# A change to a kernel

A Trainium2 kernel in raw Bass. Each change is traced through the code before it is run; then its result is given, and at the end why.

## The inputs

From the reference program:

~~~python
kernel_name = 'mk_gps_d1_gnn_r8_d6d706'
~~~

The reference program's inputs, by name, type and shape:

~~~text
x: float32 [1250, 512]
src: int32 [21250]
dst: int32 [21250]
L0_gnn_W_l: float32 [512, 512]
L0_gnn_b_l: float32 [512]
L0_gnn_W_r: float32 [512, 512]
L0_gnn_gamma: float32 [512]
L0_gnn_beta: float32 [512]
L0_mix_qkv_weight: float32 [1536, 512]
L0_mix_proj_weight: float32 [512, 512]
L0_mix_proj_bias: float32 [512]
L0_ffn_Wq: float32 [2048, 512]
L0_ffn_bq: float32 [2048]
L0_ffn_ln_g: float32 [256]
L0_ffn_ln_b: float32 [256]
L0_ffn_keys0: float32 [256, 128]
L0_ffn_keys1: float32 [256, 128]
L0_ffn_expert_down: float32 [65536, 512]
L0_ffn_expert_up: float32 [65536, 512]
~~~

## The kernel

This version passes the check below. Parts that the changes do not touch are left out, as marked.

~~~python
from contextlib import ExitStack
import concourse.bass as bass
from concourse import mybir
def build(nc, x, src, dst, W_l, b_l, W_r, gamma, beta, qkv_w, proj_w, proj_b,
          Wq, bq, ln_g, ln_b, keys0, keys1, e_down, e_up, out):
    dt = mybir.dt
    F32, F16, BF16, I32, U32, I16 = dt.float32, dt.float16, dt.bfloat16, dt.int32, dt.uint32, dt.int16
    ALU = mybir.AluOpType
    ACT = mybir.ActivationFunctionType
    AX = mybir.AxisListType
    ds = bass.ds
    N, D = x.shape
    T = 125
    NT = N // T
    KC = D // 128
    E = src.shape[0]
    NC = E // T
    CH = NC // 2
    AB = 418
    AW = 3 * AB
    EPS = 1e-5
    EPS_DEN = 1e-15
    H, QD = 8, 256
    TK = 16
    NK = keys0.shape[0]
    ROWS = [TK // (i + 1) for i in range(TK)]
    OFF = [sum(ROWS[:i]) for i in range(TK)]
    C = sum(ROWS)
    PAIRS = ((0, 1), (1, 2), (2, 3), (3, 4), (4, 5), (5, 8), (8, 16))
    GC = 4
    GROUPS_MAX = -(-NC // GC)
    RING = 2
    LO, HI = 64, 8
    TP = 126
    CODE = 512
    WSCALE = 1024.0
    LOWEST = -3.0e38
    LEAST_NORM = 1e-12
    ctx = ExitStack()
    with ctx:
        def sb(name, shape, dtype=F32):
            return ctx.enter_context(nc.sbuf_tensor(name, shape, dtype))
        def sem(name):
            return ctx.enter_context(nc.semaphore(name))
        ps = ctx.enter_context(nc.psum_tensor("ps", [128, 8, 512], F32))
# ... lines 46 to 48 left out
        projT = sb("projT", [128, KC, D])
# ... lines 50 to 53 left out
        P = arena[0:T, 0:5120].rearrange("p (t d) -> p t d", d=D)
        R = arena[0:T, 5120:10240].rearrange("p (t d) -> p t d", d=D)
        qT = arena[:, 10240:15240].rearrange("p (g n) -> p g n", n=N)
# ... lines 57 to 59 left out
        kS = arena[0:T, 20360:20872]
        vS = arena[0:T, 20872:21384]
        bl_bc = arena[0:T, 21384:21896]
        pb_bc = arena[0:T, 21896:22408]
        Mb = arena[:, 22408:22920].rearrange("p (g c) -> p g c", g=4)
        Kb = arena[:, 22920:23432].rearrange("p (g c) -> p g c", g=4)
# ... lines 66 to 107 left out
        AT = side[0:T, 2 * AW:2 * AW + NT * T].rearrange("p (s t) -> p s t", s=NT)
# ... lines 109 to 124 left out
        den = xnT[:, 0, :, :]
        pin = xnT[:, 1, :, :]
# ... lines 127 to 143 left out
        GT = hT1[:, :, :]
# ... lines 145 to 150 left out
        norms = ps[0:T, 6, 488:504]
        scores_seen, sums_open, kv_closed, gelu_open, bq_split, Wq_centered, ssq_ready = map(
            sem, "scores_seen sums_open kv_closed gelu_open bq_split Wq_centered ssq_ready".split())
        kss_ready, krs_ready, var1_ready, rstd1_ready, yvar_ready, yrstd_ready, qvar_ready, qrstd_ready, nvar_ready, \
            nrstd_ready = map(sem, ("kss_ready krs_ready var1_ready rstd1_ready yvar_ready yrstd_ready qvar_ready "
                                    "qrstd_ready nvar_ready nrstd_ready").split())
        x_loaded, edges_loaded, small_loaded, keys_loaded, up_loaded, bq_loaded = map(
            sem, "x_loaded edges_loaded small_loaded keys_loaded up_loaded bq_loaded".split())
        stage_loaded = [sem(f"stage_loaded{b}") for b in range(5)]
        pool_step, consts_ready, pad_ready, iotas_ready = map(sem, "pool_step consts_ready pad_ready iotas_ready".split())
        prep_tr, prep_act, prep_dve = map(sem, "prep_tr prep_act prep_dve".split())
        edge_cast, edge_tr, ecol_ready, ends_ready, ends_tr, bounds_ready, window_ready, window_tr, ends_out, x0_loaded = map(
            sem, "edge_cast edge_tr ecol_ready ends_ready ends_tr bounds_ready window_ready window_tr ends_out "
                 "x0_loaded".split())
        keys_normed, keys_tr, knT_ready, bq_ready = map(sem, "keys_normed keys_tr knT_ready bq_ready".split())
        dve_step = sem("dve_step")
        xn_ready, xh_ready, xs_ready, xnT_ps, hT_ps, xnT_ready, hT_ready = map(
            sem, "xn_ready xh_ready xs_ready xnT_ps hT_ps xnT_ready hT_ready".split())
        mm_ready, p_out, r_out, k_out, v_out, q_out, kv_done = map(
            sem, "mm_ready p_out r_out k_out v_out q_out kv_done".split())
        attn_ready = sem("attn_ready")
        onehots_free, onehots_ready, A_ready, A_out, AT_ps, AT_act, agg_ready, nd_ready, den_out, pin_ready, \
            proj_ready, x1_ready, mean_out, proj_out, degree_ready, pads_ready = map(sem, (
                "onehots_free onehots_ready A_ready A_out AT_ps AT_act agg_ready nd_ready den_out pin_ready "
                "proj_ready x1_ready mean_out proj_out degree_ready pads_ready").split())
        y_ready, yT_ps, yT_ready, inner_ps, gelu_ready, q_ps, qstat_ready, qh_ready, tr_ps, vT_ready, v2_ready, \
            nrm_ps, nrm_out, s_ps, sc_ready, topk_done = map(sem, (
                "y_ready yT_ps yT_ready inner_ps gelu_ready q_ps qstat_ready qh_ready tr_ps vT_ready v2_ready nrm_ps "
                "nrm_out s_ps sc_ready topk_done").split())
        topif_ready, ci_ready, cirep_ready, exp_in, exp_out, w_ready, wT_ps, wh_ready, onehot3, W_ps, W0_ready, \
            G_ready, out_ps, res_ready, stored, back_done = map(sem, (
                "topif_ready ci_ready cirep_ready exp_in exp_out w_ready wT_ps wh_ready onehot3 W_ps W0_ready G_ready "
                "out_ps res_ready stored back_done").split())
        def rows(w, g):
            return w[512 * g:512 * (g + 1), :].rearrange("(o p) d -> p o d", p=128)
        GROUPS = [(rows(qkv_w, g), qkvT[:, :, 512 * g:512 * (g + 1)]) for g in range(3)]
        GROUPS += [(rows(W_l, 0), WlT), (rows(W_r, 0), WrT), (rows(proj_w, 0), projT)]
        EARLY = len(GROUPS)
        GROUPS += [(rows(Wq, g), WqT[:, :, 512 * g:512 * (g + 1)]) for g in range(4)]
        GROUPS += [(rows(e_down, 0), downT)]
        PREP_BANK = [0, 1, 3, 4]
        BUFFERS = [stage[:, 0, :, :], stage[:, 1, :, :], arena[:, 10240:12288].rearrange("p (o d) -> p o d", o=4),
                   arena[:, 12288:14336].rearrange("p (o d) -> p o d", o=4),
                   side[:, 0:2048].rearrange("p (o d) -> p o d", o=4)]
        BUFFER_OF = [0, 1, 2, 3, 0, 1, 0, 1, 4, 0, 1]
        def loads(g):
            return BUFFER_OF[:g + 1].count(BUFFER_OF[g])
        FROM_ONE = [
# ... lines 199 to 203 left out
        def iterations(eng, prologue, iteration):
            prologue()
            iteration(0, None, 1, 2)
            with eng.Fori(1, NT - 2) as i:
                iteration(i, i - 1, i + 1, i + 2)
            iteration(NT - 2, NT - 3, NT - 1, None)
            iteration(NT - 1, NT - 2, None, None)
        def tiles(eng, iteration, last):
            iteration(0, None, None)
            iteration(1, 0, None)
            with eng.Fori(2, NT) as m:
                iteration(m, m - 1, m - 2)
            last()
# ... lines 217 to 223 left out
            def load(g):
                if loads(g) > 1:
                    before = max(e for e in range(g) if BUFFER_OF[e] == BUFFER_OF[g])
                    sp.wait_ge(prep_tr, 4 * (before + 1))
                b = BUFFER_OF[g]
                sp.dma_start(BUFFERS[b], GROUPS[g][0]).then_inc(stage_loaded[b], 16)
# ... lines 230 to 248 left out
        def _(pool):
            steps = [0]
            def step(ins):
                steps[0] += 1
                ins.then_inc(pool_step, 1)
                pool.wait_ge(pool_step, steps[0])
            def iota(ap, pattern, base=0, per_partition=0):
                step(nc.gpsimd.iota(ap, pattern=pattern, base=base, channel_multiplier=per_partition,
                                    allow_small_or_imprecise_dtypes=True))
# ... lines 258 to 271 left out
            def rsqrt(ap, ready):
                nc.gpsimd.tensor_tensor(ap, ap, minus_half[0:ap.shape[0], 0:ap.shape[1]], ALU.pow).then_inc(ready, 1)
            pool.wait_ge(small_loaded, 16 * 6)
            def iteration1(i):
                for u in range(2):
                    pool.wait_ge(var1_ready, i * 2 + (u + 1))
                    rsqrt(rs[:, u:u + 1], rstd1_ready)
                pool.wait_ge(xn_ready, i + 1)
                pool.sem_inc(sums_open, 1)
                nc.gpsimd.tensor_tensor(xs[:, ds(i, 1), :], xs[:, ds(i, 1), :], xn.unsqueeze(1), ALU.add)\
                    .then_inc(pad_ready, 1)
                pool.wait_ge(pad_ready, i + 1)
                pool.sem_inc(sums_open, 1)
                nc.gpsimd.tensor_tensor(xs[:, ds(i, 1), :], xs[:, ds(i, 1), :], pb_bc.unsqueeze(1), ALU.add)\
                    .then_inc(xs_ready, 1)
# ... lines 287 to 295 left out
            def stats(n, j):
                a = slice(2 * j, 2 * j + 2)
                pool.wait_ge(ssq_ready, n * 8 + (2 * j + 2))
                pool.sem_inc(sums_open, 1)
                nc.gpsimd.tensor_scalar(rs[:, a], ssq[:, a], EPS, None, ALU.add).then_inc(qvar_ready, 1)
                pool.wait_ge(qvar_ready, n * 4 + (j + 1))
                rsqrt(rs[:, a], qstat_ready)
            def squares(n, j):
                pool.wait_ge(vT_ready, n * 4 + (j + 2))
                pool.wait_ge(nrm_ps, n * 4 + (j + 1))
                nc.gpsimd.tensor_tensor(v2, vT, vT, ALU.mult).then_inc(v2_ready, 1)
            def inverse_norms(n):
                pool.wait_ge(nvar_ready, n + 1)
                rsqrt(nrm[:, :], nrstd_ready)
            def index_sums(i):
                pool.wait_ge(topif_ready, i + 1)
                a, b = topif[:, 0, :, :], topif[:, 1, :, :]
                for i0, i1 in PAIRS:
                    n, m = ROWS[i0], i1 - i0
                    o = ci[:, :, OFF[i0]:OFF[i0] + m * n].rearrange("p h (i j) -> p h i j", j=n)
                    last = nc.gpsimd.tensor_tensor(
                        o, a[:, :, i0:i1].unsqueeze(3).to_broadcast([T, H, m, n]),
                        b[:, :, 0:n].unsqueeze(2).to_broadcast([T, H, m, n]), ALU.add)
                last.then_inc(ci_ready, 1)
            def prologue():
                stats(0, 0)
                stats(0, 1)
                squares(0, 0)
                stats(0, 2)
                squares(0, 1)
                stats(0, 3)
                squares(0, 2)
                squares(0, 3)
                inverse_norms(0)
            def iteration(i, p, n, n2):
                if n is not None:
                    stats(n, 0)
                    stats(n, 1)
                    squares(n, 0)
                    stats(n, 2)
                    squares(n, 1)
                index_sums(i)
                if n is not None:
                    stats(n, 3)
                    squares(n, 2)
                    squares(n, 3)
                    inverse_norms(n)
            iterations(pool, prologue, iteration)
        @block.scalar
        def _(act):
            for dst_ap, src_ap in ((cols[:, 0:4], gamma.rearrange("(c p) -> p c", p=128)),
# ... lines 347 to 356 left out
            def prep(g):
                for o in (1, 3):
                    act.wait_ge(prep_tr, 4 * g + o + 1)
                    nc.scalar.activation(GROUPS[g][1][:, :, 128 * o:128 * o + 128],
                                         ps[:, PREP_BANK[o], :].rearrange("p (k q) -> p k q", k=KC), ACT.Copy)\
                        .then_inc(prep_act, 1)
# ... lines 363 to 365 left out
            def transposed(i, u):
                act.wait_ge(hT_ps, i + 2)
                for k in range(KC):
                    nc.scalar.activation(hT[u][:, k, :], ps[:, 1, T * k:T * k + T], ACT.Identity,
                                         scale=gcol[:, k:k + 1], bias=bcol[:, k:k + 1])\
                        .then_inc(hT_ready, 1)
            def iteration1(i, u, more=True):
                act.wait_ge(mm_ready, i * 5 + 1)
                nc.scalar.activation(P[:, ds(i, 1), :], ps[0:T, 2:3, :], ACT.Copy).then_inc(p_out, 1)
                act.wait_ge(mm_ready, i * 5 + 3)
                act.wait_ge(kv_done, i + 1)
                nc.scalar.activation(kS, ps[0:T, 4, :], ACT.Relu).then_inc(k_out, 1)
                if more:
                    transposed(i + 1, 1 - u)
                act.wait_ge(mm_ready, i * 5 + 5)
                nc.scalar.activation(qT[:, :, ds(i * T, T)],
                                     ps[:, 3, 0:4 * T].rearrange("p (g t) -> p g t", g=4), ACT.Relu)\
                    .then_inc(q_out, 1)
            transposed(0, 0)
            with act.Fori(0, NT // 2 - 1) as i2:
                for u in range(2):
                    iteration1(i2 * 2 + u, u)
            iteration1(NT - 2, 0)
            iteration1(NT - 1, 1, False)
            for g in range(EARLY, len(GROUPS)):
                prep(g)
            def mean_and_projection(p):
                act.wait_ge(agg_ready, p + 2)
                act.wait_ge(degree_ready, p + 2)
                act.wait_ge(x1_ready, p + 1)
                nc.scalar.activation(meanS, ps[0:T, 7, :], ACT.Identity, scale=cnt[:, 1:2]).then_inc(mean_out, 1)
                act.wait_ge(proj_ready, p + 2)
                nc.scalar.activation(projS, ps[0:T, 5, :], ACT.Copy).then_inc(proj_out, 1)
            def counts_out(m, b):
                act.wait_ge(AT_ps, m * 3 + (b + 2))
                n = min(4, NT - 4 * b)
                nc.scalar.activation(AT[:, 4 * b:4 * b + n, :],
                                     ps[0:T, 3 + b % 2, 0:n * T].rearrange("p (s t) -> p s t", s=n), ACT.Copy)\
                    .then_inc(AT_act, 1)
            def iteration2(m, p, q):
                act.wait_ge(A_ready, m + 1)
                act.wait_ge(AT_ps, m * 3 + 1)
                act.wait_ge(degree_ready, m + 1)
                nc.scalar.activation(As[:, :].rearrange("p (b a) -> p b a", b=3), ps[0:T, 0:3, 0:AB], ACT.Copy,
                                     accum_out=cnt[:, 0:1]).then_inc(A_out, 1)
                if p is not None:
                    mean_and_projection(p)
                counts_out(m, 0)
                counts_out(m, 1)
                act.wait_ge(nd_ready, m + 1)
                act.wait_ge(pin_ready, m + 1)
                nc.scalar.activation(den, ps[:, 6, 0:4 * T].rearrange("p (g t) -> p g t", g=4), ACT.Copy,
                                     bias=EPS_DEN).then_inc(den_out, 1)
                counts_out(m, 2)
            tiles(act, iteration2, lambda: mean_and_projection(NT - 1))
            def queries_in(n):
                act.wait_ge(yT_ps, n + 1)
                nc.scalar.activation(yT, ps[:, 2, 0:4 * T].rearrange("p (k t) -> p k t", k=KC), ACT.Copy)\
                    .then_inc(yT_ready, 1)
            def square(n, j):
                act.wait_ge(q_ps, n * 4 + (j + 1))
                for h in (2 * j, 2 * j + 1):
                    nc.scalar.activation(qh[:, QD * h:QD * h + QD], ps[0:T, j % 2, QD * (h % 2):QD * (h % 2) + QD],
                                         ACT.Square, scale=QD ** -0.5, accum_out=ssq[:, h:h + 1])\
                        .then_inc(ssq_ready, 1)
            def normalize(n, j):
                act.wait_ge(qstat_ready, n * 4 + (j + 1))
                for h in (2 * j, 2 * j + 1):
                    nc.scalar.activation(qh[:, QD * h:QD * h + QD], ps[0:T, j % 2, QD * (h % 2):QD * (h % 2) + QD],
                                         ACT.Identity, scale=rs[:, h:h + 1]).then_inc(qh_ready, 1)
            def affine(n, j):
                act.wait_ge(tr_ps, n * 4 + (j + 1))
                act.wait_ge(s_ps, n * 8 + (2 * j + 1))
                act.wait_ge(v2_ready, n * 4 + (j + 1))
                for f in range(2):
                    last = nc.scalar.activation(
                        vT[:, f, :, :], ps[:, 2, 2 * T * f:2 * T * f + 2 * T].rearrange("p (h t) -> p h t", h=2),
                        ACT.Identity, scale=lgc[:, f:f + 1], bias=lbc[:, f:f + 1])
                last.then_inc(vT_ready, 1)
            def scores_out(n, j, cur):
                for h in (2 * j, 2 * j + 1):
                    if cur is not None:
                        act.wait_ge(topk_done, cur * 8 + (h + 1))
                    act.wait_ge(s_ps, n * 8 + (h + 2))
                    nc.scalar.activation(sc[:, h, :, :],
                                         ps[0:T, 3 + h % 2, :].rearrange("p (f e) -> p f e", f=2), ACT.Copy)\
                        .then_inc(sc_ready, 1)
            def activate(n, p):
                if p is not None:
                    act.wait_ge(G_ready, n)
                act.wait_ge(inner_ps, n + 1)
                act.sem_inc(gelu_open, 1)
                nc.scalar.activation(gelu2[:, ds(n % 2, 1), :], ps[:, 7:8, 0:4 * T], ACT.Gelu)\
                    .then_inc(gelu_ready, 1)
            def spread_codes(i, q):
                if q == 0:
                    act.wait_ge(ci_ready, i + 1)
                a = slice(2 * q, 2 * q + 2)
                nc.scalar.activation(cirep[:, a, :, :], ci[:, a, :].unsqueeze(3).to_broadcast([T, 2, C, TK]), ACT.Copy)\
                    .then_inc(cirep_ready, 1)
            def expert_weights_out(p):
                for b in range(2):
                    act.wait_ge(W_ps, p * 2 + (b + 1))
                    c = min(64, T - 64 * b)
                    nc.scalar.activation(W0[:, 64 * b:64 * b + c, :],
                                         ps[:, 5 + b, 0:8 * c].rearrange("p (t j) -> p t j", j=8)[:, :, 0:4],
                                         ACT.Copy, scale=1.0 / WSCALE).then_inc(W0_ready, 1)
            def finish(p):
                act.wait_ge(out_ps, p + 1)
                act.wait_ge(stored, p * 16 + 1)
                nc.scalar.activation(res[:, :], ps[0:T, 7, :], ACT.Copy).then_inc(res_ready, 1)
            def exponentials(i):
                act.wait_ge(exp_in, i + 1)
                nc.scalar.activation(fs[:, :, :], fs[:, :, :], ACT.Exp).then_inc(exp_out, 1)
            def scores(n, cur, p):
                affine(n, 0)
                scores_out(n, 0, cur)
                square(n, 2)
                affine(n, 1)
                normalize(n, 2)
                if p is not None:
                    finish(p)
                scores_out(n, 1, cur)
                square(n, 3)
                affine(n, 2)
                if cur is not None:
                    spread_codes(cur, 0)
                    spread_codes(cur, 1)
                normalize(n, 3)
                if cur is not None:
                    spread_codes(cur, 2)
                    spread_codes(cur, 3)
                scores_out(n, 2, cur)
                affine(n, 3)
                activate(n, p)
                if cur is not None:
                    exponentials(cur)
                scores_out(n, 3, cur)
            def prologue():
                queries_in(0)
                square(0, 0)
                square(0, 1)
                normalize(0, 0)
                normalize(0, 1)
                scores(0, None, None)
                queries_in(1)
                square(1, 0)
                square(1, 1)
            def iteration(i, p, n, n2):
# ... lines 515 to 531 left out
                act.wait_ge(wT_ps, i + 1)
                nc.scalar.activation(wh16[:, 0:T], ps[:, 7, 0:T], ACT.Copy, scale=WSCALE).then_inc(wh_ready, 1)
                if n2 is not None:
                    square(n2, 0)
# ... lines 536 to 540 left out
        def _(dve):
            def prep(g):
                for o in (0, 2):
                    dve.wait_ge(prep_tr, 4 * g + o + 1)
                    nc.vector.tensor_copy(GROUPS[g][1][:, :, 128 * o:128 * o + 128],
                                          ps[:, PREP_BANK[o], :].rearrange("p (k q) -> p k q", k=KC))\
                        .then_inc(prep_dve, 1)
            steps = [0]
            def step(ins):
                steps[0] += 1
                ins.then_inc(dve_step, 1)
                dve.wait_ge(dve_step, steps[0])
            def clear_steps(n):
                dve.wait_ge(dve_step, n)
                dve.sem_clear(dve_step)
# ... lines 556 to 562 left out
            nc.vector.tensor_copy(ecol[:, 0:2 * NC], ps[0:T, 7, 0:2 * NC])\
                .then_inc(ecol_ready, 1)
            nc.vector.memset(ecol[:, 2 * NC:2 * NC + GC - 1], -1.0).then_inc(pads_ready, 1)
            dve.wait_ge(ends_tr, 1)
            nc.vector.tensor_copy(ends_row, ps[0:NT, 6, 0:2 * NC].rearrange("p (s c) -> p s c", s=2))\
# ... lines 568 to 572 left out
            def both_norms(i):
# ... lines 574 to 583 left out
                nc.vector.tensor_scalar(xn, xs[:, ds(i, 1), :].rearrange("p a d -> p (a d)"), mv[:, 0, 0:1],
                                        rs[:, 0:1], ALU.subtract, ALU.mult).then_inc(xn_ready, 1)
                dve.wait_ge(xn_ready, i + 1)
                nc.vector.bn_stats(bn[:, 1, :], xn).then_inc(dve_step, 1)
# ... lines 588 to 597 left out
            def transposed(i, u):
                dve.wait_ge(xnT_ps, i + 2)
                nc.vector.tensor_copy(xnT[:, u, :, :], ps[:, 0, 0:4 * T].rearrange("p (k t) -> p k t", k=KC))\
                    .then_inc(xnT_ready, 1)
            def iteration1(i, u, more=True):
                if more:
                    both_norms(i + 1)
                dve.wait_ge(mm_ready, i * 5 + 2)
                nc.vector.tensor_tensor(R[:, ds(i, 1), :], ps[0:T, 3:4, :], bl_bc.unsqueeze(1), ALU.add)\
                    .then_inc(r_out, 1)
                dve.wait_ge(kv_done, i + 1)
                if more:
                    transposed(i + 1, 1 - u)
                dve.wait_ge(mm_ready, i * 5 + 4)
                nc.vector.tensor_copy(vS, ps[0:T, 2, :]).then_inc(v_out, 1)
            dve.wait_ge(x0_loaded, 16)
            both_norms(0)
# ... lines 615 to 629 left out
            nc.vector.tensor_tensor(keysN[:, :, :], keys_raw[:, :, :], kss[:, :].unsqueeze(2).to_broadcast([128, 4, 128]),
                                    ALU.mult).then_inc(keys_normed, 1)
            dve.wait_ge(ends_out, 1)
            nc.vector.tensor_scalar(ov, ends_row[:, 1, :], tile_lo, None, ALU.is_ge)
# ... lines 634 to 654 left out
            dve.wait_ge(keys_tr, 1)
            nc.vector.tensor_copy(knT[:, :, :], ps[:, 7, :].rearrange("p (f e) -> p f e", f=2)).then_inc(knT_ready, 1)
            dve.wait_ge(kv_closed, 1)
            nc.vector.tensor_tensor(Mb[:, :, :], ps[:, 5, :].rearrange("p (g c) -> p g c", g=4),
# ... lines 659 to 678 left out
            dve.wait_ge(p_out, NT)
            dve.wait_ge(pads_ready, 1)
            def onehots(m):
                first = dve.value_load(bounds[0:1, 0, ds(m, 1)], min_val=0, max_val=NC)
                groups = dve.value_load(bounds[0:1, 1, ds(m, 1)], min_val=0, max_val=GROUPS_MAX)
                before = dve.value_load(bounds[0:1, 2, ds(m, 1)], min_val=0, max_val=GROUPS_MAX * NT)
                with dve.Fori(0, groups) as n:
                    k = before + n
                    slot = k % RING
                    dve.wait_ge(onehots_free, k + 1)
                    for u in range(GC):
                        nc.vector.tensor_scalar(S1[:, ds(slot, 1), u, :].rearrange("p a n -> p (a n)"), iotaN[0:T, :],
                                                ecol[:, ds(first + n * GC + u, 1)], None, ALU.is_equal)
                        last = nc.vector.tensor_scalar(D1[:, ds(slot, 1), u, 0:T].rearrange("p a n -> p (a n)"),
                                                       iotaN[0:T, ds(m * T, T)], ecol[:, ds(first + n * GC + (u + NC), 1)],
                                                       None, ALU.is_equal)
                    last.then_inc(onehots_ready, 1)
            def attend(p):
                dve.wait_ge(A_out, p + 2)
                dve.wait_ge(mean_out, p + 1)
                nc.vector.tensor_scalar(cnt[:, 1:2], cnt[:, 0:1], 1.0, None, ALU.max).then_inc(dve_step, 1)
                dve.wait_ge(dve_step, 1)
                nc.vector.reciprocal(cnt[:, 1:2], cnt[:, 1:2]).then_inc(degree_ready, 1)
                dve.wait_ge(den_out, p + 1)
                nc.vector.reciprocal(den, den).then_inc(dve_step, 1)
                dve.wait_ge(dve_step, 2)
                nc.vector.tensor_tensor(pin, ps[:, 5, 0:4 * T].rearrange("p (g t) -> p g t", g=4), den, ALU.mult)\
                    .then_inc(pin_ready, 1)
            def sum_up(q, k=2):
                dve.wait_ge(mean_out, q + 2)
                nc.vector.tensor_tensor(gnn[:, :].unsqueeze(1), meanS.unsqueeze(1), R[:, ds(q, 1), :], ALU.add)\
                    .then_inc(dve_step, 1)
                dve.wait_ge(dve_step, k + 1)
                nc.vector.scalar_tensor_tensor(out=gnn[:, :].unsqueeze(1), in0=gnn[:, :].unsqueeze(1), scalar=0.0,
                                               in1=xs[:, ds(q, 1), :], op0=ALU.max, op1=ALU.add).then_inc(dve_step, 1)
                dve.wait_ge(dve_step, k + 2)
                dve.wait_ge(proj_out, q + 2)
                nc.vector.tensor_tensor(xs[:, ds(q, 1), :], gnn[:, :].unsqueeze(1), projS.unsqueeze(1), ALU.add)\
                    .then_inc(x1_ready, 1)
                dve.wait_ge(x1_ready, q + 2)
                dve.sem_inc(scores_seen, 1)
                nc.vector.bn_stats(bn[:, 0, :], xs[:, ds(q, 1), :].rearrange("p a d -> p (a d)")).then_inc(dve_step, 1)
                dve.wait_ge(dve_step, k + 3)
                nc.vector.bn_aggr(mv[:, 0, :], bn[:, 0, :]).then_inc(dve_step, 1)
                dve.wait_ge(dve_step, k + 4)
                nc.vector.tensor_scalar(x1rstd[:, ds(q, 1)], mv[:, 0, 1:2], EPS, None, ALU.add)
                nc.vector.tensor_copy(x1mean[:, ds(q, 1)], mv[:, 0, 0:1]).then_inc(yvar_ready, 1)
            def iteration2(m, p, q):
                onehots(m)
                if p is not None:
                    attend(p)
                if q is not None:
                    sum_up(q)
                if p is not None and q is None:
                    dve.wait_ge(prep_act, 2 * len(GROUPS))
                    dve.wait_ge(prep_dve, 2 * len(GROUPS))
                    nc.vector.tensor_reduce(wmean[:, :, :], WqT.rearrange("p k (h e) -> p k h e", h=H), AX.X, ALU.add)\
                        .then_inc(dve_step, 1)
                    dve.wait_ge(dve_step, 3)
                    nc.vector.tensor_scalar(wmean[:, :, :], wmean[:, :, :], 1.0 / QD, None, ALU.mult)\
                        .then_inc(dve_step, 1)
                    clear_steps(4)
                elif p is not None:
                    clear_steps(6)
            def center_weights(ks):
                w = WqT.rearrange("p k (h e) -> p k h e", h=H)
                for k in ks:
                    last = nc.vector.tensor_tensor(w[:, k, :, :], w[:, k, :, :],
                                                   wmean[:, k, :].unsqueeze(2).to_broadcast([128, H, QD]), ALU.subtract)
                last.then_inc(Wq_centered, 1)
            def norm_x1(n, first=False):
                if not first:
                    dve.wait_ge(yT_ps, n)
                nc.vector.tensor_scalar(y, xs[:, ds(n, 1), :].rearrange("p a d -> p (a d)"), x1mean[:, ds(n, 1)],
                                        x1rstd[:, ds(n, 1)], ALU.subtract, ALU.mult).then_inc(y_ready, 1)
            def last_tiles():
                sum_up(NT - 2, 0)
                clear_steps(4)
                center_weights((0, 1))
                attend(NT - 1)
                clear_steps(2)
                center_weights((2, 3))
                dve.wait_ge(yrstd_ready, 1)
                norm_x1(0, True)
                sum_up(NT - 1, 0)
                clear_steps(4)
            tiles(dve, iteration2, last_tiles)
            count = [0]
            def done(ins):
                count[0] += 1
                ins.then_inc(dve_step, 1)
                return count[0]
            def need(k):
                dve.wait_ge(dve_step, k)
# ... lines 773 to 787 left out
            def sort_scores(i, h):
                dve.wait_ge(sc_ready, i * H + (h + 2))
                dve.sem_inc(scores_seen, 1)
                two_rounds([(sc[:, h, f, :], sc2[:, f, :], top[:, f, h, :], topi[:, f, h, :]) for f in range(2)])\
                    .then_inc(topk_done, 1)
            def norms_out(n):
                dve.wait_ge(nrm_ps, n * 4 + 5)
                nc.vector.tensor_scalar(nrm[:, :], norms, LEAST_NORM ** 2, None, ALU.max).then_inc(nvar_ready, 1)
            def pair_and_weigh(i, n, n2):
# ... lines 797 to 843 left out
                nc.vector.tensor_tensor(fs, fs, esum[:, :].unsqueeze(2).to_broadcast([T, H, TK]),
                                        ALU.mult).then_inc(w_ready, 1)
                if n is not None:
                    norms_out(n)
# ... lines 848 to 872 left out
            def apply_weights(p):
# ... lines 874 to 882 left out
                nc.vector.tensor_tensor(GT, W0.rearrange("p t j -> p j t"),
                                        gelu2[:, ds(p % 2, 1), :].rearrange("p a (j t) -> p (a j) t", t=T),
                                        ALU.mult).then_inc(G_ready, 1)
            def prologue():
                done(nc.vector.tensor_copy(iotaL, iotaN[:, 0:LO].unsqueeze(2).to_broadcast([128, LO, TP])))
# ... lines 888 to 902 left out
            def iteration(i, p, n, n2):
                for h in range(1, H):
                    if p is not None:
                        sort_scores(i, h)
                    if p is not None and h == 4:
                        apply_weights(p)
                pair_and_weigh(i, n, n2)
                clear_steps(count[0])
                count[0] = 0
# ... lines 912 to 914 left out
        def _(pe):
            def prep(g):
                b = BUFFER_OF[g]
                pe.wait_ge(stage_loaded[b], 16 * loads(g))
                for o in range(4):
                    if g > 0:
                        pe.wait_ge(prep_act if o % 2 else prep_dve, 2 * g + o // 2 - 1)
                    for k in range(KC):
                        last = nc.tensor.transpose(ps[:, PREP_BANK[o], 128 * k:128 * k + 128],
                                                   BUFFERS[b][:, o, 128 * k:128 * k + 128], ident[:, :])
                    last.then_inc(prep_tr, 1)
# ... lines 926 to 955 left out
            def product(bank, lhs, w):
                for k in range(KC):
                    last = nc.tensor.matmul(ps[0:T, bank, :], lhs[:, k, :], w[:, k, :],
                                            start=(k == 0), stop=(k == KC - 1))
                last.then_inc(mm_ready, 1)
            def iteration1(i, u, more=True):
                pe.wait_ge(hT_ready, i * 4 + 5)
                pe.wait_ge(v_out, i + 1)
                product(2, hT[u], WlT)
                pe.wait_ge(q_out, i + 1)
                product(3, hT[u], WrT)
                pe.wait_ge(xnT_ready, i + 2)
                pe.wait_ge(k_out, i + 1)
                product(4, xnT[:, u, :, :], qkvT[:, :, 512:1024])
                if more:
                    transposes(i + 1)
                pe.wait_ge(p_out, i + 1)
                product(2, xnT[:, u, :, :], qkvT[:, :, 1024:1536])
                pe.wait_ge(r_out, i + 1)
                for g in range(4):
                    for k in range(KC):
                        last = nc.tensor.matmul(ps[:, 3, T * g:T * g + T], qkvT[:, k, 128 * g:128 * g + 128],
                                                xnT[:, u, k, :], start=(k == 0), stop=(k == KC - 1))
                last.then_inc(mm_ready, 1)
                pe.wait_ge(k_out, i + 2)
                pe.wait_ge(v_out, i + 2)
                for g in range(4):
                    c = slice(128 * g, 128 * g + 128)
                    nc.tensor.matmul(ps[:, 5, c], kS[:, c], vS[:, c], start=False, stop=False,
                                     skip_group_check=True)
                    last = nc.tensor.matmul(ps[:, 6, g:g + 1], kS[:, c], ones[0:T, :], start=False, stop=False,
                                            skip_group_check=True)
                last.then_inc(kv_done, 1)
            transposes(0)
            with pe.Fori(0, NT // 2 - 1) as i2:
                for u in range(2):
                    iteration1(i2 * 2 + u, u)
            iteration1(NT - 2, 0)
            iteration1(NT - 1, 1, False)
            pe.wait_ge(keys_normed, 1)
            pe.wait_ge(ecol_ready, 1)
# ... lines 997 to 1002 left out
            last.then_inc(window_tr, 1)
            nc.tensor.matmul(ps[:, 5, :], zero16[:, 0:128], zero16[:, :], start=False, stop=True)
            nc.tensor.matmul(ps[:, 6, 0:4], zero16[:, 0:128], zero16[:, 0:4], start=False, stop=True).then_inc(kv_closed, 1)
            pe.wait_ge(q_out, NT + 1)
            pe.wait_ge(k_out, NT + 1)
            for g in range(EARLY, len(GROUPS)):
                prep(g)
            pe.wait_ge(attn_ready, 2)
            pe.wait_ge(prep_act, 2 * len(GROUPS))
            pe.wait_ge(prep_dve, 2 * len(GROUPS))
            pe.wait_ge(q_out, NT + 1)
            pe.wait_ge(bounds_ready, 1)
            pe.sem_inc(onehots_free, RING)
            def counts(m):
                pe.wait_ge(A_out, m + 1)
                for b in range(3):
                    nc.tensor.matmul(ps[0:T, b, 0:AB], zero16[0:1, 0:T], zero16[0:1, 0:AB], start=True, stop=False)
                groups = pe.value_load(bounds[0:1, 1, ds(m, 1)], min_val=0, max_val=GROUPS_MAX)
                before = pe.value_load(bounds[0:1, 2, ds(m, 1)], min_val=0, max_val=GROUPS_MAX * NT)
                with pe.Fori(0, groups) as n:
                    k = before + n
                    slot = k % RING
                    pe.wait_ge(onehots_ready, k + 1)
                    for u in range(GC):
                        d_ap = D1[:, ds(slot, 1), u, 0:T].rearrange("p a n -> p (a n)")
                        for b in range(3):
                            last = nc.tensor.matmul(ps[0:T, b, 0:AB], d_ap,
                                                    S1[:, ds(slot, 1), u, AB * b:AB * b + AB].rearrange("p a n -> p (a n)"),
                                                    start=False, stop=False, skip_group_check=True)
                    last.then_inc(onehots_free, 1)
                for b in range(3):
                    last = nc.tensor.matmul(ps[0:T, b, 0:AB], zero16[0:1, 0:T], zero16[0:1, 0:AB], start=False, stop=True)
                last.then_inc(A_ready, 1)
            def aggregate(p):
                pe.wait_ge(AT_act, p * 3 + 4)
                pe.wait_ge(mean_out, p + 1)
                for s in range(NT):
                    last = nc.tensor.matmul(ps[0:T, 7, :], AT[:, s, :], P[:, s, :], start=(s == 0),
                                            stop=(s == NT - 1))
                last.then_inc(agg_ready, 1)
            def project(p):
                pe.wait_ge(pin_ready, p + 2)
                for g in range(4):
                    last = nc.tensor.matmul(ps[0:T, 5, :], pin[:, g, :], projT[:, g, :], start=(g == 0),
                                            stop=(g == 3))
                last.then_inc(proj_ready, 1)
            def transpose_counts(m, b):
                if b == 0:
                    pe.wait_ge(A_out, m + 2)
                    pe.wait_ge(AT_act, m * 3 + 1)
                elif b == 2:
                    pe.wait_ge(AT_act, m * 3 + 2)
                for s in range(4 * b, min(4 * b + 4, NT)):
                    last = nc.tensor.transpose(ps[0:T, 3 + b % 2, T * (s % 4):T * (s % 4) + T],
                                               As[:, T * s:T * s + T], ident[0:T, 0:T])
                last.then_inc(AT_ps, 1)
            def attention(m):
                pe.wait_ge(proj_out, m + 1)
                for g in range(4):
                    q_ap = qT[:, g, ds(m * T, T)]
                    nc.tensor.matmul(ps[:, 5, T * g:T * g + T], Mb[:, g, :], q_ap, start=True, stop=True)
                    last = nc.tensor.matmul(ps[:, 6, T * g:T * g + T], Kb[:, g, :], q_ap, start=True, stop=True)
                last.then_inc(nd_ready, 1)
            def iteration2(m, p, q):
                counts(m)
                if p is not None:
                    aggregate(p)
                    project(p)
                transpose_counts(m, 0)
                transpose_counts(m, 1)
                attention(m)
                transpose_counts(m, 2)
            def last_tile():
                aggregate(NT - 1)
                project(NT - 1)
            tiles(pe, iteration2, last_tile)
            pe.wait_ge(knT_ready, 1)
            pe.wait_ge(bq_ready, 48)
            pe.wait_ge(Wq_centered, 1)
            pe.wait_ge(up_loaded, 16)
            def queries(n, j):
                pe.wait_ge(qh_ready, n * 8 + max(2 * j - 2, 0) + 1)
                for k in range(KC):
                    nc.tensor.matmul(ps[0:T, j % 2, :], yT[:, k, :], WqT[:, k, 512 * j:512 * j + 512],
                                     start=(k == 0), stop=False)
                nc.tensor.matmul(ps[0:T, j % 2, :], onesb[:, :], bq3[:, 512 * j:512 * j + 512], start=False,
                                 stop=True).then_inc(q_ps, 1)
            def transpose_y(n):
                pe.wait_ge(y_ready, n + 1)
                pe.wait_ge(vT_ready, n * 4 + 1)
                for k in range(KC):
                    last = nc.tensor.transpose(ps[:, 2, T * k:T * k + T], y[:, 128 * k:128 * k + 128],
                                               ident[0:T, 0:T])
                last.then_inc(yT_ps, 1)
            def head(n):
                pe.wait_ge(yT_ready, n + 1)
                queries(n, 0)
                queries(n, 1)
            def transpose_queries(n, j):
                pe.wait_ge(qh_ready, n * 8 + (2 * j + 3))
                pe.wait_ge(vT_ready, n * 4 + (j + 1))
                for f in range(2):
                    for h in range(2):
                        c0 = QD * (2 * j + h) + 128 * f
                        last = nc.tensor.transpose(ps[:, 2, T * (2 * f + h):T * (2 * f + h) + T],
                                                   qh[:, c0:c0 + 128], ident[0:T, 0:T])
                last.then_inc(tr_ps, 1)
            def scores(n, j):
                pe.wait_ge(vT_ready, n * 4 + (j + 2))
                for h in range(2):
                    hh = 2 * j + h
                    pe.wait_ge(sc_ready, n * 8 + (max(hh - 1, 0) + 1))
                    for f in range(2):
                        last = nc.tensor.matmul(ps[0:T, 3 + h, NK * f:NK * f + NK], vT[:, f, h, :], knT[:, f, :],
                                                start=True, stop=True)
                    last.then_inc(s_ps, 1)
            def query_norms(n, j):
                pe.wait_ge(v2_ready, n * 4 + (j + 2))
                for h in range(2):
                    for f in range(2):
                        c = H * f + 2 * j + h
                        last = nc.tensor.matmul(norms[:, c:c + 1], v2[:, f, h, :], ones[:, :], start=True,
                                                stop=True)
                last.then_inc(nrm_ps, 1)
            def inner(n, cur, p):
                if p is not None:
                    pe.wait_ge(res_ready, n)
                elif cur is not None:
                    pe.wait_ge(gelu_ready, n)
                for b in range(4):
                    for k in range(KC):
                        last = nc.tensor.matmul(ps[:, 7, T * b:T * b + T], downT[:, k, 128 * b:128 * b + 128],
                                                yT[:, k, :], start=(k == 0), stop=(k == KC - 1))
                last.then_inc(inner_ps, 1)
            def body(n, cur, p):
                transpose_queries(n, 0)
                queries(n, 2)
# ... lines 1140 to 1158 left out
            def expert_weights(p):
                pe.wait_ge(onehot3, p * 2 + 1)
                pe.wait_ge(G_ready, p + 1)
                for t in range(T):
                    if t == 64:
                        pe.wait_ge(onehot3, p * 2 + 2)
                    for g in range(2):
                        last = nc.tensor.matmul(ps[64 * g:64 * g + 64, 5 + t // 64, 8 * (t % 64):8 * (t % 64) + 8],
                                                Lh[:, :, t], Hh[:, 0:2, g:HI:2, t], start=True, stop=True)
                    if t == 63 or t == T - 1:
                        last.then_inc(W_ps, 1)
            def output(p):
                pe.wait_ge(G_ready, p + 2)
                for j in range(4):
                    nc.tensor.matmul(ps[0:T, 7, :], GT[:, j, :], up[:, j, :], start=(j == 0), stop=False)
                nc.tensor.matmul(ps[0:T, 7, :], ident[0:T, 0:T], xs[:, ds(p, 1), :].rearrange("p a d -> p (a d)"),
                                 start=False, stop=True).then_inc(out_ps, 1)
            def prologue():
                transpose_y(0)
                head(0)
                body(0, None, None)
                transpose_y(1)
                head(1)
# ... lines 1182 to 1203 left out
_INS = ["x", "src", "dst", "L0_gnn_W_l", "L0_gnn_b_l", "L0_gnn_W_r", "L0_gnn_gamma", "L0_gnn_beta",
        "L0_mix_qkv_weight", "L0_mix_proj_weight", "L0_mix_proj_bias", "L0_ffn_Wq", "L0_ffn_bq", "L0_ffn_ln_g",
        "L0_ffn_ln_b", "L0_ffn_keys0", "L0_ffn_keys1", "L0_ffn_expert_down", "L0_ffn_expert_up"]
def kernel(**inputs):
# ... lines 1208 to 1213 left out
    for name in _INS:
        a = _np.ascontiguousarray(inputs[name])
        arrays[f"in_{name}"] = a
        args.append(nc.dram_tensor(f"in_{name}", a.shape, _mybir.dt.from_np(a.dtype), kind="ExternalInput").ap())
    args.append(nc.dram_tensor("out", inputs["x"].shape, _mybir.dt.float32, kind="ExternalOutput").ap())
# ... lines 1219 to 1222 left out
~~~

## The check

Each version is built for the chip and then run in the instruction-level simulator with its race detector on. The run must end, and the outputs must be finite and agree with the reference within bounds. A version can fail by a data race, a semaphore race, a deadlock, NaN or inf, wrong values, a read of memory that it has not written, or a refusal by the build. The simulator fills memory that was never written with NaN and refuses most reads of bytes that still belong to an earlier tile.

## Change 1, to the kernel above

~~~diff
--- before.py
+++ after.py
@@ -169,10 +169,12 @@
         mm_ready, p_out, r_out, k_out, v_out, q_out, kv_done = map(
             sem, "mm_ready p_out r_out k_out v_out q_out kv_done".split())
         attn_ready = sem("attn_ready")
-        onehots_free, onehots_ready, A_ready, A_out, AT_ps, AT_act, agg_ready, nd_ready, den_out, pin_ready, \
-            proj_ready, x1_ready, mean_out, proj_out, degree_ready, pads_ready = map(sem, (
-                "onehots_free onehots_ready A_ready A_out AT_ps AT_act agg_ready nd_ready den_out pin_ready "
-                "proj_ready x1_ready mean_out proj_out degree_ready pads_ready").split())
+        onehots_free, onehots_ready, A_ready, A_out, AT_ps, AT_act, agg_ready, den_ps, den_out, pin_ready, \
+            proj_ready, x1_ready, mean_out, proj_out, degree_ready, pads_ready, mixed_ps, \
+            mixed_ready = map(sem, (
+                "onehots_free onehots_ready A_ready A_out AT_ps AT_act agg_ready den_ps den_out pin_ready "
+                "proj_ready x1_ready mean_out proj_out degree_ready pads_ready mixed_ps "
+                "mixed_ready").split())
         y_ready, yT_ps, yT_ready, inner_ps, gelu_ready, q_ps, qstat_ready, qh_ready, tr_ps, vT_ready, v2_ready, \
             nrm_ps, nrm_out, s_ps, sc_ready, topk_done = map(sem, (
                 "y_ready yT_ps yT_ready inner_ps gelu_ready q_ps qstat_ready qh_ready tr_ps vT_ready v2_ready nrm_ps "
@@ -389,6 +391,8 @@
             iteration1(NT - 1, 1, False)
             for g in range(EARLY, len(GROUPS)):
                 prep(g)
+            act.wait_ge(mixed_ps, 1)
+            nc.scalar.activation(projT[:, :, :], ps[:, 4:8, :], ACT.Copy).then_inc(mixed_ready, 1)
             def mean_and_projection(p):
                 act.wait_ge(agg_ready, p + 2)
                 act.wait_ge(degree_ready, p + 2)
@@ -412,7 +416,7 @@
                     mean_and_projection(p)
                 counts_out(m, 0)
                 counts_out(m, 1)
-                act.wait_ge(nd_ready, m + 1)
+                act.wait_ge(den_ps, m + 1)
                 act.wait_ge(pin_ready, m + 1)
                 nc.scalar.activation(den, ps[:, 6, 0:4 * T].rearrange("p (g t) -> p g t", g=4), ACT.Copy,
                                      bias=EPS_DEN).then_inc(den_out, 1)
@@ -480,6 +484,9 @@
             def scores(n, cur, p):
                 affine(n, 0)
                 scores_out(n, 0, cur)
+                if p is None and cur is not None:
+                    for q in range(4):
+                        spread_codes(cur, q)
                 square(n, 2)
                 affine(n, 1)
                 normalize(n, 2)
@@ -488,11 +495,11 @@
                 scores_out(n, 1, cur)
                 square(n, 3)
                 affine(n, 2)
-                if cur is not None:
+                if p is not None:
                     spread_codes(cur, 0)
                     spread_codes(cur, 1)
                 normalize(n, 3)
-                if cur is not None:
+                if p is not None:
                     spread_codes(cur, 2)
                     spread_codes(cur, 3)
                 scores_out(n, 2, cur)
@@ -702,7 +709,7 @@
                 dve.wait_ge(den_out, p + 1)
                 nc.vector.reciprocal(den, den).then_inc(dve_step, 1)
                 dve.wait_ge(dve_step, 2)
-                nc.vector.tensor_tensor(pin, ps[:, 5, 0:4 * T].rearrange("p (g t) -> p g t", g=4), den, ALU.mult)\
+                nc.vector.tensor_tensor(pin, qT[:, :, ds(p * T, T)], den, ALU.mult)\
                     .then_inc(pin_ready, 1)
             def sum_up(q, k=2):
                 dve.wait_ge(mean_out, q + 2)
@@ -981,7 +988,7 @@
                 pe.wait_ge(v_out, i + 2)
                 for g in range(4):
                     c = slice(128 * g, 128 * g + 128)
-                    nc.tensor.matmul(ps[:, 5, c], kS[:, c], vS[:, c], start=False, stop=False,
+                    nc.tensor.matmul(ps[:, 5, c], vS[:, c], kS[:, c], start=False, stop=False,
                                      skip_group_check=True)
                     last = nc.tensor.matmul(ps[:, 6, g:g + 1], kS[:, c], ones[0:T, :], start=False, stop=False,
                                             skip_group_check=True)
@@ -1013,6 +1020,10 @@
             pe.wait_ge(q_out, NT + 1)
             pe.wait_ge(bounds_ready, 1)
             pe.sem_inc(onehots_free, RING)
+            pe.wait_ge(knT_ready, 1)
+            for g in range(4):
+                last = nc.tensor.matmul(ps[:, 4 + g, :], Mb[:, g, :], projT[:, g, :], start=True, stop=True)
+            last.then_inc(mixed_ps, 1)
             def counts(m):
                 pe.wait_ge(A_out, m + 1)
                 for b in range(3):
@@ -1042,6 +1053,7 @@
                 last.then_inc(agg_ready, 1)
             def project(p):
                 pe.wait_ge(pin_ready, p + 2)
+                pe.wait_ge(proj_out, p + 1)
                 for g in range(4):
                     last = nc.tensor.matmul(ps[0:T, 5, :], pin[:, g, :], projT[:, g, :], start=(g == 0),
                                             stop=(g == 3))
@@ -1056,21 +1068,21 @@
                     last = nc.tensor.transpose(ps[0:T, 3 + b % 2, T * (s % 4):T * (s % 4) + T],
                                                As[:, T * s:T * s + T], ident[0:T, 0:T])
                 last.then_inc(AT_ps, 1)
-            def attention(m):
-                pe.wait_ge(proj_out, m + 1)
+            def denominators(m):
                 for g in range(4):
-                    q_ap = qT[:, g, ds(m * T, T)]
-                    nc.tensor.matmul(ps[:, 5, T * g:T * g + T], Mb[:, g, :], q_ap, start=True, stop=True)
-                    last = nc.tensor.matmul(ps[:, 6, T * g:T * g + T], Kb[:, g, :], q_ap, start=True, stop=True)
-                last.then_inc(nd_ready, 1)
+                    last = nc.tensor.matmul(ps[:, 6, T * g:T * g + T], Kb[:, g, :], qT[:, g, ds(m * T, T)],
+                                            start=True, stop=True)
+                last.then_inc(den_ps, 1)
             def iteration2(m, p, q):
                 counts(m)
                 if p is not None:
                     aggregate(p)
                     project(p)
+                if p is None:
+                    pe.wait_ge(mixed_ready, 1)
                 transpose_counts(m, 0)
                 transpose_counts(m, 1)
-                attention(m)
+                denominators(m)
                 transpose_counts(m, 2)
             def last_tile():
                 aggregate(NT - 1)
~~~

### Trace

1. The hunks in diff order.
 - Semaphores: `nd_ready` becomes `den_ps`; `mixed_ps` and `mixed_ready` are new.
 - ACT, before the second phase: waits `mixed_ps`, then copies PSUM banks 4 to 7 into `projT`.
 - ACT `iteration2`: the wait before `den` is now on `den_ps`.
 - ACT `scores`: when `p is None and cur is not None`, all four `spread_codes` run right after `scores_out(n, 0, cur)`. The two later pairs run only when `p is not None`.
 - DVE `attend`: `pin` multiplies `qT` instead of bank 5.
 - PE `iteration1`: the operands into bank 5 are swapped.
 - PE: new mixing matmuls into banks 4 to 7, after a wait on `knT_ready`.
 - PE `project`: new wait `proj_out, p + 1`.
 - PE `attention` becomes `denominators`, without its bank 5 matmul and without its `proj_out` wait. `iteration2` waits `mixed_ready` for the first tile.

2. Does the algebra still hold? A matmul gives `lhsT.T @ rhs`. Bank 5 now accumulates vᵀk, so `Mb[:, g, :]` is indexed [v, k]. The mixing matmul gives the sum over v of `Mb[v,k] * projT[v,d]`, indexed [k, d]. `project` then sums `pin[k,t]` times that over k, with `pin` equal to q times the reciprocal of `den`. This equals the old result if the mask is block-diagonal by head, since `den` is then the same on all rows of one head. The mask's construction and the lines after the `Mb` product are left out. Shapes agree: [128,128] by [128,512] per g, and `projT` is [128, 4, 512] against `ps[:, 4:8, :]`. The printed lines show no disagreement.

3. Do the mixing matmuls meet earlier readers of banks 4 to 7? Bank 4 was drained by `prep`, covered by PE's `pe.wait_ge(prep_act, 2 * len(GROUPS))`, and earlier by `k_out` at NT + 1. Bank 7 was read into `ecol` and `knT`, closed by `ecol_ready` and the new `pe.wait_ge(knT_ready, 1)`. Bank 5 was read for `Mb`, and PE passed `attn_ready` at 2; its producers are left out. Bank 6's readers include `ends_row`, upstream of the bounds. `start=True` on whole banks clears the old accumulation bits.

4. Is `projT` ordered? The mixing matmuls read it after both prep counts are full. ACT overwrites it only after `mixed_ps`, which is attached to the last matmul. The Trainium skill says that matmuls complete in program order, so all four are done by then. PE waits `mixed_ready` at 1 before it touches banks 3, 4 and 6, and `counts(0)` writes only banks 0 to 2. The first `project` comes at m = 1, after that wait. Closed.

5. What went with `proj_out, m + 1` in `attention`? It protected bank 5 and, indirectly, bank 6. For bank 5, `project(p)` now has `pe.wait_ge(proj_out, p + 1)`: for p = 0 this is met by the starting one, for p = 1 it needs the copy of p = 0. For bank 6, `denominators(m)` follows `project(m - 1)`, which waits `pin_ready, m + 1`; that `pin` followed `den_out`, so ACT has read the bank. At m = 0, `mixed_ready` covers it. Closed at m = 0, at a middle trip and at NT - 1.

6. Can `pin` for p be overwritten while `project(p - 1)` reads it? `attend(p)` waits `den_out, p + 1`. That follows `den_ps` of tile p, issued on PE after `project(p - 1)`, and matmuls complete in order. Closed. The new `qT` operand is SBUF with shape [128, 4, 125], equal to `den`. Whether something in the left-out layout overlays `qT` before `attend(NT - 1)` cannot be read here.

7. Next, the moved `spread_codes`. The first steady call is `iteration(0, None, 1, 2)`. Its `scores` call on ACT lies in left-out lines, but the definition's pattern and the prologue's `scores(0, None, None)` fix the arguments as n = 1, cur = 0, p = None. The new order on ACT is: `affine(1,0)`, `scores_out(1,0,0)`, `spread_codes(0, 0..3)`, `square(1,2)`, `affine(1,1)`, and so on. `spread_codes(0, 0)` begins with `act.wait_ge(ci_ready, i + 1)`, that is `ci_ready >= 1`.

8. Could `ci_ready` already hold 1 from the start? The wait is `i + 1` for item i, and one increment comes per `index_sums(i)`. A starting one would have made the old wait guard nothing at i = 0, so the plain reading is a start from 0. The sole printed producer is `last.then_inc(ci_ready, 1)` in Pool's `index_sums`.

9. When does Pool reach `index_sums(0)`? Its iteration is printed in full. With n = 1 it runs `stats(1,0)`, `stats(1,1)`, `squares(1,0)`, `stats(1,2)`, `squares(1,1)`, then `index_sums(0)`. `stats(1,2)` begins with `pool.wait_ge(ssq_ready, n * 8 + (2 * j + 2))`, that is 8 + 6 = 14.

10. What is `ssq_ready` at that point? Each `square` adds 2. ACT's `square(0, 0..3)` gives 8, and `square(1,0)` and `square(1,1)` in the prologue bring it to 12. The next increments come from `square(1,2)`, which the change leaves behind `spread_codes(0, 0)`. Even a start at one would give only 13.

11. Is the cycle real? ACT waits for `ci_ready`, made by Pool after `stats(1,2)`; Pool waits for `ssq_ready` 14, made by ACT after `spread_codes`. `squares(1,1)` also needs `vT_ready` from `affine(1,1)`, again behind the same ACT wait. Both are in-order instruction streams, so no schedule frees either. In the old order, `square(n, 2)` and `affine(n, 1)` stood before `spread_codes`, so Pool could reach `index_sums`. DVE's topk for tile 0 cannot help, since it feeds `topif_ready`, which Pool has not come to.

12. Does the middle trip have it? With p given, `spread_codes` keeps its old place after `affine(n, 2)`. Only the first iteration is hit, which is enough to stop everything.

13. Weighing: the attention rewrite looks ordered on the printed lines, with the `qT` lifetime and the hidden mask as residual risks. The ACT and Pool cycle at tile 0 is met on every schedule and rests on printed orders, apart from the `scores` call site. The forecast is that the run stops there with both engines waiting for ever.

Verdict before the run: it deadlocks (chance of passing: 4 in 100).

### Result

The version deadlocked.

~~~text
DeadlockException: Deadlock detected!
simulate(): machine quiescent with 25 timeline(s) still parked — deadlock:
  core 0 I-2290: parked on SemWait { wait: SyncWait { sync_type: semaphore, id: 201, ant_name: Some("cirep_ready"), wait_mode: sem_ge_imm, wait_value: Some(2), wait_reg: None }, receive_overhead_ns: 7 }
  core 0 I-257: parked on SemWait { wait: SyncWait { sync_type: semaphore, id: 106, ant_name: Some("ssq_ready"), wait_mode: sem_ge_imm, wait_value: Some(14), wait_reg: None }, receive_overhead_ns: 8 }
  core 0 I-4588: parked on SemWait { wait: SyncWait { sync_type: semaphore, id: 192, ant_name: Some("vT_ready"), wait_mode: sem_ge_imm, wait_value: Some(7), wait_reg: None }, receive_overhead_ns: 12 }
[cut]
~~~

## Trying a fix

Steps 9 to 11 found this: `ssq_ready` 14 is Pool's wait in `stats(1, 2)`, and `vT_ready` 7 needs `affine(1, 1)`; `cirep_ready` 2 likely waits behind `spread_codes`. The message is cut. The repair must put `square(1, 2)` and `affine(1, 1)` before `ci_ready`'s wait; the old positions do.

~~~diff
--- before.py
+++ after.py
@@ -485,7 +485,4 @@
                 affine(n, 0)
                 scores_out(n, 0, cur)
-                if p is None and cur is not None:
-                    for q in range(4):
-                        spread_codes(cur, q)
                 square(n, 2)
                 affine(n, 1)
@@ -496,9 +493,9 @@
                 square(n, 3)
                 affine(n, 2)
-                if p is not None:
+                if cur is not None:
                     spread_codes(cur, 0)
                     spread_codes(cur, 1)
                 normalize(n, 3)
-                if p is not None:
+                if cur is not None:
                     spread_codes(cur, 2)
                     spread_codes(cur, 3)
~~~

With `spread_codes` back after `affine(n, 2)`, ACT feeds `stats(1, 2)` and `squares(1, 1)` before it waits for `ci_ready`, in the order that passed before. The attention rewrite stays whole. Its second phase evidently ran to its end before the deadlock. Left to fear are values, should the hidden mask not be block-diagonal, and a hidden overlay of `qT`; both weigh little. Chance of passing: 91 in 100.

The patched version passed the check.

The run confirms that the old places free ACT and Pool and that the rest passes the check; the patched version was not run on a chip. It cures the fault but gives up the early spreading at the first tile. The cause's "The repair must put" is too strong: `index_sums(i)` itself waits only for `topif_ready`, so running it on Pool before `stats(n, 2)` may also break the cycle. The lines that raise `topif_ready` are left out. No run tested the three edits apart.

## Why change 1 failed

ACT waits for `ci_ready` 1 ahead of `square(1, 2)`, and Pool waits for `ssq_ready` 14 ahead of `index_sums(0)`, so neither in-order stream can pass its wait. The printed part of the message shows Pool's wait; ACT's wait is read from the code. Before the change, `square(n, 2)` and `affine(n, 1)` stood ahead of the spreading on ACT, so Pool could always reach `index_sums`. The Trainium skill's page on debugging hangs lists unsatisfiable semaphore waits as a hang cause, so a chip would hang too (not run).

The trace in hindsight. The forecast before the first run was right, and steps 9 to 11 decided it. Pool stands at its wait in `stats(1, 2)`, before `squares(1, 1)`, so the parked `vT_ready` waiter is on another engine, likely PE; it too shows that `affine(1, 1)` did not run.

Step 7 rested on a `scores` call in left-out lines, and step 8 inferred the start of `ci_ready`; the deadlock bears both out. Steps 2, 3 and 6 left the mask, the producers of `attn_ready` and the `qT` overlay open. The patched version keeps that code and passes, so the simulator raises nothing there; the chip was not run.

To carry over. When a wait is moved earlier on one engine, list the increments now behind it and check whether the awaited increment needs one of them first, directly or through other engines, separately for the first iteration.
